# A change to a kernel

A Trainium2 kernel in Tile for eight cores. Each change is traced through the code before it is run; then its result is given, and at the end why.

## The inputs

From the reference program:

~~~python
kernel_name = 'mk_seq_preln_d1_jaxref_r8_15c86d'
~~~

The reference program's inputs, by name, type and shape, before any split over the cores:

~~~text
L0_attn_x: bfloat16 [32, 256, 128]
L0_attn_W_hg: bfloat16 [384, 128]
L0_attn_b_hg: bfloat16 [384]
L0_attn_W_out: bfloat16 [128, 192]
L0_attn_b_out: bfloat16 [128]
L0_attn_h0: bfloat16 [192]
L0_ffn_ln1_g: bfloat16 [128]
L0_ffn_ln1_b: bfloat16 [128]
L0_ffn_ln2_g: bfloat16 [128]
L0_ffn_ln2_b: bfloat16 [128]
L0_ffn_Wq: bfloat16 [128, 128]
L0_ffn_Wk: bfloat16 [128, 128]
L0_ffn_Wv: bfloat16 [128, 128]
L0_ffn_Wo: bfloat16 [128, 128]
L0_ffn_Wg: bfloat16 [128, 8]
L0_ffn_W1: bfloat16 [8, 128, 512]
L0_ffn_b1: bfloat16 [8, 512]
L0_ffn_W2: bfloat16 [8, 512, 128]
L0_ffn_b2: bfloat16 [8, 128]
~~~

## The kernel

This version passes the check below. Lines that stand in the diff are not repeated here, as marked.

~~~python
# ... lines 1 to 3 stand in the diff
F16 = mybir.dt.float16
BF = mybir.dt.bfloat16
U16 = mybir.dt.uint16
ACT = mybir.ActivationFunctionType
# ... lines 8 to 319 stand in the diff
~~~

## The check

Each version is built for the chip and then run in the instruction-level simulator with its race detector on. The run must end, and the outputs must be finite and agree with the reference within bounds. A version can fail by a data race, a semaphore race, a deadlock, NaN or inf, wrong values, a read of memory that it has not written, or a refusal by the build. The simulator fills memory that was never written with NaN and refuses most reads of bytes that still belong to an earlier tile. Tile gives a tile its slot at its first write; tiles of one tag take their slots in the order in which the code first writes them, while other ready work may be reordered; a deadlock over slots is found when the kernel is built.

## Change 1, to the kernel above

~~~diff
--- before.py
+++ after.py
@@ -1,3 +1,4 @@
+import heapq
 import math
 from concourse import mybir
 F32 = mybir.dt.float32
@@ -8,312 +9,394 @@
 ALU = mybir.AluOpType
 AX = mybir.AxisListType
 EPS = 1e-5
+NS = 4
+SC = 1.0 / math.sqrt(8.0)
 def input_shard_spec():
     return {"L0_attn_x": (("core_a", "core_b", "hbm"), None, None)}
+def weave(streams):
+    heap = [(t0, i, g) for i, (t0, g) in enumerate(streams)]
+    heapq.heapify(heap)
+    while heap:
+        t, i, g = heapq.heappop(heap)
+        try:
+            dt = next(g)
+        except StopIteration:
+            continue
+        heapq.heappush(heap, (t + dt, i, g))
 def kernel(tc, ins, outs):
     nc = tc.nc
     ins = {k: v[:] for k, v in ins.items()}
     x = ins["L0_attn_x"]
     out = outs[0][:]
-    NS = 4
+    V, S, G, T = nc.vector, nc.scalar, nc.gpsimd, nc.tensor
     with (
         tc.sbuf_pool(name="cst", bufs=1) as cst,
         tc.sbuf_pool(name="wk", bufs=2) as wk,
-        tc.sbuf_pool(name="pp", bufs=3) as pp,
+        tc.sbuf_pool(name="pp", bufs=4) as pp,
         tc.psum_pool(name="big", bufs=2) as big,
-        tc.psum_pool(name="sm", bufs=4) as sm,
+        tc.psum_pool(name="pa", bufs=2) as pa,
+        tc.psum_pool(name="pcp", bufs=1) as pcp,
+        tc.psum_pool(name="pst", bufs=1) as pst,
     ):
-        xs = []
-        for s in range(NS):
-            t = cst.tile([128, 2, 128], BF, name=f"x{s}")
-            nc.sync.dma_start(out=t[:], in_=x[s].rearrange("(p j) d -> p j d", j=2))
-            xs.append(t)
+        xs = [cst.tile([128, 2, 128], BF, name=f"x{s}") for s in range(NS)]
         whg = cst.tile([96, 4, 128], BF, name="whg")
-        nc.scalar.dma_start(out=whg[:], in_=ins["L0_attn_W_hg"].rearrange("(c p) d -> p c d", p=96))
         bhg = cst.tile([96, 4], BF, name="bhg")
         h0 = cst.tile([96, 2], BF, name="h0")
         wout = cst.tile([128, 192], BF, name="wout")
+        vecs = cst.tile([128, 4], BF, name="vecs")
+        wq4 = cst.tile([128, 4, 128], BF, name="wq4")
+        wg = cst.tile([128, 8], BF, name="wg")
+        w1 = cst.tile([128, 8, 512], BF, name="w1")
+        b1 = cst.tile([1, 4096], BF, name="b1")
+        b2 = cst.tile([8, 128], BF, name="b2")
+        w2 = cst.tile([128, 8, 4, 128], BF, name="w2")
+        woT = cst.tile([97, 2, 128], BF, name="woT")
+        nc.sync.dma_start(out=xs[0][:], in_=x[0].rearrange("(p j) d -> p j d", j=2))
+        nc.scalar.dma_start(out=whg[:], in_=ins["L0_attn_W_hg"].rearrange("(c p) d -> p c d", p=96))
         nc.scalar.dma_start(out=wout[:], in_=ins["L0_attn_W_out"])
+        S.preload_act_table(ACT.Exp)
         with nc.allow_non_contiguous_dma("tiny vectors"):
-            nc.scalar.dma_start(out=bhg[:], in_=ins["L0_attn_b_hg"].rearrange("(c p) -> p c", p=96))
-            nc.scalar.dma_start(out=h0[:], in_=ins["L0_attn_h0"].rearrange("(c p) -> p c", p=96))
-            vecs = cst.tile([128, 4], BF, name="vecs")
+            nc.sync.dma_start(out=bhg[:], in_=ins["L0_attn_b_hg"].rearrange("(c p) -> p c", p=96))
+            nc.sync.dma_start(out=h0[:], in_=ins["L0_attn_h0"].rearrange("(c p) -> p c", p=96))
+            nc.sync.dma_start(out=woT[96:97, 1, :], in_=ins["L0_attn_b_out"].unsqueeze(0))
+            for s in range(1, NS):
+                nc.sync.dma_start(out=xs[s][:], in_=x[s].rearrange("(p j) d -> p j d", j=2))
             for i, n in enumerate(["L0_ffn_ln1_g", "L0_ffn_ln1_b", "L0_ffn_ln2_g", "L0_ffn_ln2_b"]):
-                nc.gpsimd.dma_start(out=vecs[:, i : i + 1], in_=ins[n].unsqueeze(1))
-        wq4 = cst.tile([128, 4, 128], BF, name="wq4")
+                nc.sync.dma_start(out=vecs[:, i : i + 1], in_=ins[n].unsqueeze(1))
         for i, n in enumerate("qkvo"):
             nc.sync.dma_start(out=wq4[:, i, :], in_=ins["L0_ffn_W" + n])
-        wg = cst.tile([128, 8], BF, name="wg")
+        nc.sync.dma_start(out=w1[:], in_=ins["L0_ffn_W1"].rearrange("e d f -> d e f"))
+        nc.sync.dma_start(out=b1[:], in_=ins["L0_ffn_b1"].rearrange("e f -> (e f)").unsqueeze(0))
         nc.sync.dma_start(out=wg[:], in_=ins["L0_ffn_Wg"])
-        w1 = cst.tile([128, 8, 512], BF, name="w1")
-        nc.sync.dma_start(out=w1[:], in_=ins["L0_ffn_W1"].rearrange("e d f -> d e f"))
-        b1 = cst.tile([1, 4096], BF, name="b1")
-        nc.sync.dma_start(out=b1[:], in_=ins["L0_ffn_b1"].rearrange("e f -> (e f)").unsqueeze(0))
-        b2 = cst.tile([8, 128], BF, name="b2")
         nc.sync.dma_start(out=b2[:], in_=ins["L0_ffn_b2"])
-        w2 = cst.tile([128, 8, 4, 128], BF, name="w2")
         nc.sync.dma_start(out=w2[:], in_=ins["L0_ffn_W2"].rearrange("e (p c) d -> p e c d", c=4))
+        nhalf = cst.tile([128, 2], F32, name="nhalf")
+        G.memset(nhalf[:], -0.5)
+        mq = cst.tile([96, 1], F32, name="mq")
+        G.memset(mq[:], -0.25)
         idf = cst.tile([128, 128], F32, name="idf")
-        nc.gpsimd.memset(idf[:], 0.0)
-        nc.gpsimd.affine_select(out=idf[:], in_=idf[:], compare_op=ALU.not_equal, fill=1.0, base=0,
-                                pattern=[[-1, 128]], channel_multiplier=1)
+        G.memset(idf[:], 0.0)
+        G.affine_select(out=idf[:], in_=idf[:], compare_op=ALU.not_equal, fill=1.0, base=0,
+                        pattern=[[-1, 128]], channel_multiplier=1)
         ident = cst.tile([128, 128], F16, name="ident")
-        nc.gpsimd.tensor_copy(ident[:], idf[:])
+        G.tensor_copy(ident[:], idf[:])
         identb = cst.tile([128, 128], BF, name="identb")
-        nc.gpsimd.tensor_copy(identb[:], idf[:])
-        nhalf = cst.tile([128, 4], F32, name="nhalf")
-        nc.gpsimd.memset(nhalf[:], -0.5)
+        G.tensor_copy(identb[:], idf[:])
+        n1 = [cst.tile([128, 2, 128], F16, name=f"n1_{i}") for i in range(NS)]
+        n2 = [cst.tile([128, 2, 128], F32, name=f"n2_{i}") for i in range(NS)]
+        vaug = [cst.tile([128, 2, 16, 9], F16, name=f"vaug{i}") for i in range(NS)]
+        hs = [cst.tile([97, 2, 256], F16, name=f"hs{i}") for i in range(NS)]
+        qk = [cst.tile([128, 2, 256], F16, name=f"qk{i}") for i in range(NS)]
+        qm = [cst.tile([128, 4, 256], F16, name=f"qm{i}") for i in range(NS)]
+        x1s = [cst.tile([128, 2, 128], F32, name=f"x1_{i}") for i in range(NS)]
+        x2s = [cst.tile([128, 2, 128], F32, name=f"x2_{i}") for i in range(NS)]
+        mTs = [cst.tile([128, 2, 128], F16, name=f"mT{i}") for i in range(NS)]
+        wts = [cst.tile([128, 2, 8], F32, name=f"wts{i}") for i in range(NS)]
+        acs = [cst.tile([128, 2, 128], F32, name=f"ac{i}") for i in range(NS)]
+        vecf = cst.tile([128, 4], F32, name="vecf")
         hm = cst.tile([128, 4], F32, name="hm")
-        nc.vector.reduce_sum(hm[:], idf[:].rearrange("p (r j d) -> p j r d", r=4, j=4), axis=AX.XY)
-        iota8 = cst.tile([128, 8], F32, name="iota8")
-        nc.gpsimd.iota(iota8[:], pattern=[[1, 8]], base=0, channel_multiplier=0, allow_small_or_imprecise_dtypes=True)
+        iota8 = cst.tile([128, 2, 8], F32, name="iota8")
         e127 = cst.tile([1, 128], F16, name="e127")
-        nc.gpsimd.memset(e127[:], 0.0)
-        nc.gpsimd.memset(e127[:, 127:128], 1.0)
-        vecf = cst.tile([128, 4], F32, name="vecf")
-        nc.vector.tensor_copy(vecf[:], vecs[:])
-        n1 = [cst.tile([128, 2, 128], F16, name=f"n1_{i}") for i in range(NS)]
-        n2 = [cst.tile([128, 2, 128], F16, name=f"n2_{i}") for i in range(NS)]
-        for t in n1 + n2:
-            nc.gpsimd.memset(t[:, :, 127:128], 1.0)
-        vaug = [cst.tile([128, 2, 16, 9], F16, name=f"vaug{i}") for i in range(NS)]
-        for t in vaug:
-            nc.gpsimd.memset(t[:, :, :, 8:9], 1.0)
-        hs = [cst.tile([97, 2, 256], F16, name=f"hs{i}") for i in range(NS)]
-        for t in hs:
-            nc.gpsimd.memset(t[96:97, :, :], 1.0)
+        A = cst.tile([128, 128], F16, name="A")
+        A32 = cst.tile([128, 128], F32, name="A32")
+        wg32 = cst.tile([128, 8], F32, name="wg32")
+        w1f = cst.tile([128, 8, 4, 128], F16, name="w1f")
+        wgf = cst.tile([128, 8], F32, name="wgf")
         whc = cst.tile([96, 4, 128], F16, name="whc")
-        for c in range(4):
-            nc.vector.tensor_scalar(whc[:, c, 0:127], whg[:, c, 0:127], whg[:, c, 127:128], 2.0 if c < 2 else 1.0,
-                                    ALU.subtract, ALU.mult)
-        nc.vector.tensor_scalar(whc[:, 0:2, 127], bhg[:, 0:2], 2.0, None, ALU.mult)
-        nc.vector.tensor_copy(whc[:, 2:4, 127], bhg[:, 2:4])
         whT = cst.tile([128, 4, 96], F16, name="whT")
-        pt = sm.tile([128, 4, 96], F16, name="pt", tag="sm")
-        for c in range(4):
-            nc.tensor.transpose(pt[:, c, :], whc[:, c, :], ident[0:96, 0:96])
-        nc.scalar.copy(whT[:], pt[:])
-        woT = cst.tile([97, 2, 128], BF, name="woT")
-        pt2 = sm.tile([96, 2, 128], BF, name="pt2", tag="sm")
-        for c in range(2):
-            nc.tensor.transpose(pt2[:, c, :], wout[:, 96 * c : 96 * c + 96], identb[:])
-        nc.vector.tensor_scalar(woT[0:96], pt2[:], 0.25, None, ALU.mult)
-        nc.gpsimd.memset(woT[96:97, 0, :], 0.0)
-        nc.gpsimd.dma_start(out=woT[96:97, 1, :], in_=ins["L0_attn_b_out"].unsqueeze(0))
-        th0 = cst.tile([96, 2], F32, name="th0")
-        nc.scalar.activation(th0[:], h0[:], ACT.Tanh, scale=0.5)
         h0s = cst.tile([96, 2], F32, name="h0s")
-        nc.vector.scalar_tensor_tensor(h0s[:], h0[:], 2.0, th0[:], ALU.mult, ALU.max)
-        nc.vector.tensor_scalar(h0s[:], h0s[:], 1.0, 2.0, ALU.add, ALU.mult)
+        yo = cst.tile([128, NS, 256], BF, name="yo")
+        every = cst.tile([128, NS, 8, 256], BF, name="every")
+        def cp(eng, o, i):
+            if eng is S:
+                S.copy(o, i)
+            else:
+                eng.tensor_copy(o, i)
+        def prep_gru():
+            G.memset(n1[0][:, :, 127:128], 1.0)
+            yield 1.7
+            for c in (2, 3, 0, 1):
+                V.tensor_scalar(whc[:, c, 0:127], whg[:, c, 0:127], whg[:, c, 127:128], 2.0 if c < 2 else 1.0,
+                                ALU.subtract, ALU.mult)
+            V.tensor_copy(whc[:, 2:4, 127], bhg[:, 2:4])
+            V.tensor_scalar(whc[:, 0:2, 127], bhg[:, 0:2], 2.0, 1.0, ALU.mult, ALU.add)
+            yield 0.5
+            pt = pa.tile([128, 4, 96], F16, name="pt", tag="pa")
+            for c in range(4):
+                T.transpose(pt[:, c, :], whc[:, c, :], ident[0:96, 0:96])
+            S.copy(whT[:], pt[:])
+            yield 0.5
+            pt2 = pst.tile([96, 2, 128], BF, name="pt2", tag="pst")
+            for c in range(2):
+                T.transpose(pt2[:, c, :], wout[:, 96 * c : 96 * c + 96], identb[:])
+            S.mul(woT[0:96], pt2[:], 0.25)
+            G.memset(woT[96:97, 0, :], 0.0)
+            yield 0.2
+            th0 = cst.tile([96, 2], F32, name="th0")
+            S.activation(th0[:], h0[:], ACT.Tanh, scale=0.5)
+            V.scalar_tensor_tensor(h0s[:], h0[:], 2.0, th0[:], ALU.mult, ALU.max)
+            V.tensor_scalar(h0s[:], h0s[:], 1.0, 2.0, ALU.add, ALU.mult)
+            for t in hs:
+                G.memset(t[96:97, :, :], 1.0)
+            yield 0.5
+            V.reduce_sum(hm[:], idf[:].rearrange("p (r j d) -> p j r d", r=4, j=4), axis=AX.XY)
+            V.tensor_copy(vecf[:], vecs[:])
+            for t in n1[1:] + n2:
+                G.memset(t[:, :, 127:128], 1.0)
+            for t in vaug:
+                G.memset(t[:, :, :, 8:9], 1.0)
+        def prep_moe():
+            G.iota(iota8[:], pattern=[[0, 2], [1, 8]], base=0, channel_multiplier=0, allow_small_or_imprecise_dtypes=True)
+            G.memset(e127[:], 0.0)
+            G.memset(e127[:, 127:128], 1.0)
+            um = cst.tile([128, 128], F32, name="um")
+            G.affine_select(out=um[:], in_=idf[:], compare_op=ALU.not_equal, fill=-1.0, base=-127,
+                            pattern=[[0, 128]], channel_multiplier=1)
+            V.tensor_scalar(A32[:], um[:], vecf[:, 2:3], None, ALU.mult)
+            V.tensor_copy(A32[:, 127:128], vecf[:, 3:4])
+            G.tensor_copy(A[:], A32[:])
+            G.tensor_copy(wg32[:], wg[:])
+            yield 2.0
+            pw = pst.tile([128, 8], F32, name="pwg", tag="pst")
+            T.matmul(pw[:], lhsT=A32[:], rhs=wg32[:], start=True, stop=True)
+            V.tensor_copy(wgf[:], pw[:])
+            yield 1.0
+            for e in range(8):
+                pw = pst.tile([128, 512], F32, name="pw", tag="pst")
+                T.matmul(pw[:], lhsT=A[:], rhs=w1[:, e, :], start=True, stop=False)
+                T.matmul(pw[:], lhsT=e127[:], rhs=b1[:, 512 * e : 512 * e + 512], start=False, stop=True)
+                cp(S if e < 6 else V, w1f[:, e].rearrange("d c p -> d p c"), pw[:].rearrange("d (p c) -> d p c", c=4))
+                yield 0.7
         def stats(src, name):
             st = wk.tile([128, 2, 6], F32, name=f"st{name}")
             mv = wk.tile([128, 2, 2], F32, name=f"mv{name}")
             for j in range(2):
-                nc.vector.bn_stats(st[:, j, :], src[:, j, :])
-            for j in range(2):
-                nc.vector.bn_aggr(mv[:, j, :], st[:, j, :])
+                V.bn_stats(st[:, j, :], src[:, j, :])
+            for j in range(2):
+                V.bn_aggr(mv[:, j, :], st[:, j, :])
             return mv
-        x1s, x2s, res, qm, kT = [], [], [], [], []
-        for s in range(NS):
+        def front(s):
+            ev = S if s < 2 else V
             mv = stats(xs[s], "a")
             rs = wk.tile([128, 2], F32, name="rsa")
-            nc.gpsimd.tensor_scalar(rs[:], mv[:, :, 1], EPS, None, ALU.add)
-            nc.gpsimd.tensor_tensor(rs[:], rs[:], nhalf[:, 0:2], ALU.pow)
-            for j in range(2):
-                nc.vector.tensor_scalar(n1[s][:, j, 0:127], xs[s][:, j, 0:127], mv[:, j, 0:1], rs[:, j : j + 1],
-                                        ALU.subtract, ALU.mult)
-            pn = sm.tile([128, 2, 128], F16, name="pn", tag="sm")
-            for j in range(2):
-                nc.tensor.transpose(pn[:, j, :], n1[s][:, j, :], ident[:])
+            V.tensor_scalar(rs[:], mv[:, :, 1], EPS, None, ALU.add)
+            G.tensor_tensor(rs[:], rs[:], nhalf[:], ALU.pow)
+            yield 1.6
+            for j in range(2):
+                V.tensor_scalar(n1[s][:, j, 0:127], xs[s][:, j, 0:127], mv[:, j, 0:1], rs[:, j : j + 1],
+                                ALU.subtract, ALU.mult)
+            yield 0.5
+            pn = pa.tile([128, 2, 128], F16, name="pn", tag="pa")
+            for j in range(2):
+                T.transpose(pn[:, j, :], n1[s][:, j, :], ident[:])
             nT = wk.tile([128, 128, 2], F16, name="nT")
-            nc.vector.tensor_copy(nT[:].rearrange("d p j -> d j p"), pn[:])
-            hg = big.tile([96, 4, 256], F32, name="hg", tag="big")
-            for c in (2, 3, 0, 1):
-                nc.tensor.matmul(hg[:, c, :], lhsT=whT[:, c, :], rhs=nT[:].rearrange("d p j -> d (p j)"), start=True, stop=True)
+            cp(ev, nT[:].rearrange("d p j -> d j p"), pn[:])
+            yield 0.9
+            nTf = nT[:].rearrange("d p j -> d (p j)")
+            hgg = pa.tile([96, 2, 256], F32, name="hgg", tag="pa")
+            for c in range(2):
+                T.matmul(hgg[:, c, :], lhsT=whT[:, 2 + c, :], rhs=nTf, start=True, stop=True)
             tg = wk.tile([96, 2, 256], F16, name="tg")
-            nc.scalar.activation(tg[:], hg[:, 2:4, :], ACT.Tanh, scale=0.5)
+            S.activation(tg[:], hgg[:], ACT.Tanh, scale=0.5)
+            hgh = pa.tile([96, 2, 256], F32, name="hgh", tag="pa")
+            for c in range(2):
+                T.matmul(hgh[:, c, :], lhsT=whT[:, c, :], rhs=nTf, start=True, stop=True)
             th = wk.tile([96, 2, 256], F16, name="th")
-            nc.scalar.activation(th[:], hg[:, 0:2, :], ACT.Tanh, scale=0.25)
+            S.activation(th[:], hgh[:], ACT.Tanh, scale=0.25, bias=mq[:])
+            yield 1.2
+            z2 = wk.tile([96, 2, 256], F16, name="z2")
+            V.tensor_scalar(z2[:], tg[:], 1.0, None, ALU.add)
             ca = wk.tile([96, 2, 256], F16, name="ca")
-            nc.vector.tensor_scalar(ca[:], tg[:], -0.5, 0.5, ALU.mult, ALU.add)
-            z2 = wk.tile([96, 2, 256], F16, name="z2")
-            nc.vector.tensor_scalar(z2[:], tg[:], 1.0, None, ALU.add)
+            V.tensor_scalar(ca[:], tg[:], -0.5, 0.5, ALU.mult, ALU.add)
+            yield 0.4
             u = wk.tile([96, 2, 256], F16, name="u")
-            nc.vector.tensor_tensor(u[:], hg[:, 0:2, :], th[:], ALU.max)
+            V.scalar_tensor_tensor(u[:], th[:], 1.0, hgh[:], ALU.add, ALU.max)
+            yield 0.7
             cb = wk.tile([96, 2, 256], F16, name="cb")
-            nc.vector.scalar_tensor_tensor(cb[:], u[:], 1.0, z2[:], ALU.add, ALU.mult)
+            V.tensor_mul(cb[:], u[:], z2[:])
+            yield 0.4
             for c in range(2):
-                nc.vector.tensor_tensor_scan(hs[s][0:96, c, :], ca[:, c, :], cb[:, c, :], h0s[:, c : c + 1], ALU.mult, ALU.add)
-            py = sm.tile([128, 2, 128], F32, name="py", tag="sm")
-            for j in range(2):
-                nc.tensor.matmul(py[:, j, :], lhsT=hs[s][:, 0, j::2], rhs=woT[:, 0, :], start=True, stop=False)
-                nc.tensor.matmul(py[:, j, :], lhsT=hs[s][:, 1, j::2], rhs=woT[:, 1, :], start=False, stop=True)
-            x1 = cst.tile([128, 2, 128], F32, name=f"x1_{s}")
-            nc.vector.tensor_add(x1[:], py[:], xs[s][:])
-            x1s.append(x1)
+                V.tensor_tensor_scan(hs[s][0:96, c, :], ca[:, c, :], cb[:, c, :], h0s[:, c : c + 1], ALU.mult, ALU.add)
+                yield 0.65
+            py = pa.tile([128, 2, 128], F32, name="py", tag="pa")
+            for j in range(2):
+                T.matmul(py[:, j, :], lhsT=hs[s][:, 0, j::2], rhs=woT[:, 0, :], start=True, stop=False)
+                T.matmul(py[:, j, :], lhsT=hs[s][:, 1, j::2], rhs=woT[:, 1, :], start=False, stop=True)
+            x1 = x1s[s]
+            V.tensor_add(x1[:], py[:], xs[s][:])
+            yield 0.9
             mv = stats(x1, "b")
-            r = wk.tile([128, 4], F32, name="rb")
-            nc.gpsimd.tensor_scalar(r[:, 0:2], mv[:, :, 1], EPS, None, ALU.add)
-            nc.gpsimd.tensor_scalar(r[:, 2:4], mv[:, :, 1], 1.0 + EPS, EPS * EPS, ALU.mult, ALU.add)
-            nc.gpsimd.tensor_tensor(r[:], r[:], nhalf[:], ALU.pow)
+            r2 = wk.tile([128, 2], F32, name="r2")
+            V.tensor_scalar(r2[:], mv[:, :, 1], 1.0 + EPS, EPS * EPS, ALU.mult, ALU.add)
+            G.tensor_tensor(r2[:], r2[:], nhalf[:], ALU.pow)
+            yield 1.6
             nh = wk.tile([128, 2, 128], F16, name="nh")
             for j in range(2):
-                nc.vector.tensor_scalar(nh[:, j, :], x1[:, j, :], mv[:, j, 0:1], r[:, 2 + j : 3 + j], ALU.subtract, ALU.mult)
-            x2 = cst.tile([128, 2, 128], F32, name=f"x2_{s}")
-            for j in range(2):
-                nc.gpsimd.tensor_scalar(x2[:, j, :], x1[:, j, :], mv[:, j, 0:1], r[:, j : j + 1], ALU.subtract, ALU.mult)
-            x2s.append(x2)
-            ph = sm.tile([128, 2, 128], F16, name="ph", tag="sm")
-            for j in range(2):
-                nc.tensor.transpose(ph[:, j, :], nh[:, j, :], ident[:])
+                V.tensor_scalar(nh[:, j, :], x1[:, j, :], mv[:, j, 0:1], r2[:, j : j + 1], ALU.subtract, ALU.mult)
+            yield 0.5
+            ph = pa.tile([128, 2, 128], F16, name="ph", tag="pa")
+            for j in range(2):
+                T.transpose(ph[:, j, :], nh[:, j, :], ident[:])
             hT = wk.tile([128, 2, 128], F16, name="hT")
-            nc.vector.tensor_scalar(hT[:], ph[:], vecf[:, 0:1], vecf[:, 1:2], ALU.mult, ALU.add)
+            V.tensor_scalar(hT[:], ph[:], vecf[:, 0:1], vecf[:, 1:2], ALU.mult, ALU.add)
+            yield 0.8
             hTf = hT[:].rearrange("d j p -> d (j p)")
-            pq = sm.tile([128, 2, 256], F32, name="pq", tag="sm")
-            nc.tensor.matmul(pq[:, 0, :], lhsT=wq4[:, 0, :], rhs=hTf, start=True, stop=True)
-            nc.tensor.matmul(pq[:, 1, :], lhsT=wq4[:, 1, :], rhs=hTf, start=True, stop=True)
-            qT = wk.tile([128, 256], F16, name="qT")
-            nc.vector.tensor_copy(qT[:], pq[:, 0, :])
-            qms = cst.tile([128, 4, 256], F16, name=f"qm{s}")
+            pq = pa.tile([128, 2, 256], F32, name="pq", tag="pa")
+            T.matmul(pq[:, 0, :], lhsT=wq4[:, 0, :], rhs=hTf, start=True, stop=True)
+            T.matmul(pq[:, 1, :], lhsT=wq4[:, 1, :], rhs=hTf, start=True, stop=True)
+            cp(ev, qk[s][:], pq[:])
+            yield 1.0
             for j in range(4):
-                nc.vector.tensor_scalar(qms[:, j, :], qT[:], hm[:, j : j + 1], None, ALU.mult)
-            qm.append(qms)
-            ks = wk.tile([128, 1], F32, name="ks")
-            nc.vector.reduce_sum(ks[:], pq[:, 1, :], axis=AX.X)
-            nc.vector.tensor_scalar(ks[:], ks[:], 1.0 / 256, None, ALU.mult)
-            kTt = cst.tile([128, 256], F16, name=f"kT{s}")
-            nc.vector.tensor_scalar(kTt[:], pq[:, 1, :], ks[:], None, ALU.subtract)
-            kT.append(kTt)
-            pv = sm.tile([128, 2, 128], F32, name="pv", tag="sm")
-            for j in range(2):
-                nc.tensor.matmul(pv[:, j, :], lhsT=hT[:, j, :], rhs=wq4[:, 2, :], start=True, stop=True)
-            nc.vector.tensor_copy(vaug[s][:, :, :, 0:8], pv[:].rearrange("p j (h d) -> p j h d", d=8))
-        A = cst.tile([128, 128], F16, name="A")
-        um = cst.tile([128, 128], F32, name="um")
-        nc.gpsimd.affine_select(out=um[:], in_=idf[:], compare_op=ALU.not_equal, fill=-1.0, base=-127,
-                                pattern=[[0, 128]], channel_multiplier=1)
-        nc.vector.tensor_scalar(A[:], um[:], vecf[:, 2:3], None, ALU.mult)
-        nc.vector.tensor_copy(A[:, 127:128], vecf[:, 3:4])
-        w1f = cst.tile([128, 8, 4, 128], F16, name="w1f")
-        for e in range(8):
-            pw = sm.tile([128, 512], F32, name="pw", tag="sm")
-            nc.tensor.matmul(pw[:], lhsT=A[:], rhs=w1[:, e, :], start=True, stop=False)
-            nc.tensor.matmul(pw[:], lhsT=e127[:], rhs=b1[:, 512 * e : 512 * e + 512], start=False, stop=True)
-            nc.vector.tensor_copy(w1f[:, e].rearrange("d c p -> d p c"), pw[:].rearrange("d (p c) -> d p c", c=4))
-        wgf = cst.tile([128, 8], F16, name="wgf")
-        pw = sm.tile([128, 8], F32, name="pwg", tag="sm")
-        nc.tensor.matmul(pw[:], lhsT=A[:], rhs=wg[:], start=True, stop=True)
-        nc.vector.tensor_copy(wgf[:], pw[:])
-        SC = 1.0 / math.sqrt(8.0)
-        acc, n2T, wts = [], [], []
-        for s in range(NS):
-            pc = sm.tile([128, 2, 16, 9], F32, name="pc", tag="sm")
+                V.tensor_scalar(qm[s][:, j, :], qk[s][:, 0, :], hm[:, j : j + 1], None, ALU.mult)
+            pv = pa.tile([128, 2, 128], F32, name="pv", tag="pa")
+            for j in range(2):
+                T.matmul(pv[:, j, :], lhsT=hT[:, j, :], rhs=wq4[:, 2, :], start=True, stop=True)
+            cp(ev, vaug[s][:, :, :, 0:8], pv[:].rearrange("p j (h d) -> p j h d", d=8))
+            yield 0.9
+            r1 = wk.tile([128, 2], F32, name="r1")
+            G.tensor_scalar(r1[:], mv[:, :, 1], EPS, None, ALU.add)
+            G.tensor_tensor(r1[:], r1[:], nhalf[:], ALU.pow)
+            for j in range(2):
+                G.tensor_scalar(x2s[s][:, j, :], x1[:, j, :], mv[:, j, 0:1], r1[:, j : j + 1], ALU.subtract, ALU.mult)
+        pcs = {}
+        def attn(s):
+            pc = pcp.tile([128, 2, 16, 9], F32, name="pc", tag="pcp")
+            pcs[s] = pc
+            pend = None
+            def pvmm(heads, p):
+                for i, h in enumerate(heads):
+                    for qt in range(2):
+                        for kt in range(2):
+                            T.matmul(pc[:, qt, h, :], lhsT=p[:, i, kt, 128 * qt : 128 * qt + 128],
+                                     rhs=vaug[s][:, kt, h, :], start=(kt == 0), stop=(kt == 1))
             for hp in range(8):
                 sc = big.tile([128, 2, 2, 256], F32, name="sc", tag="big")
-                heads = [(hp % 4) + 4 * (2 * (hp // 4)), (hp % 4) + 4 * (2 * (hp // 4) + 1)]
+                heads = [(hp % 4) + 8 * (hp // 4), (hp % 4) + 8 * (hp // 4) + 4]
                 for i, h in enumerate(heads):
                     r, j = h // 4, h % 4
                     for kt in range(2):
-                        nc.tensor.matmul(sc[:, i, kt, :], lhsT=kT[s][32 * r : 32 * r + 32, 128 * kt : 128 * kt + 128],
-                                         rhs=qm[s][32 * r : 32 * r + 32, j, :], start=True, stop=True)
+                        T.matmul(sc[:, i, kt, :], lhsT=qk[s][32 * r : 32 * r + 32, 1, 128 * kt : 128 * kt + 128],
+                                 rhs=qm[s][32 * r : 32 * r + 32, j, :], start=True, stop=True)
                 p = pp.tile([128, 2, 2, 256], BF, name="p")
-                nc.scalar.activation(p[:], sc[:], ACT.Exp, scale=SC)
-                for i, h in enumerate(heads):
-                    for qt in range(2):
-                        for kt in range(2):
-                            nc.tensor.matmul(pc[:, qt, h, :], lhsT=p[:, i, kt, 128 * qt : 128 * qt + 128],
-                                             rhs=vaug[s][:, kt, h, :], start=(kt == 0), stop=(kt == 1))
+                S.activation(p[:], sc[:], ACT.Exp, scale=SC)
+                if pend is not None:
+                    pvmm(*pend)
+                pend = (heads, p)
+                yield 0.92
+            pvmm(*pend)
+        def post(s):
+            pc = pcs[s]
             rec = wk.tile([128, 2, 16], F32, name="rec")
-            nc.vector.reciprocal(rec[:], pc[:, :, :, 8])
+            V.reciprocal(rec[:], pc[:, :, :, 8])
             cx = wk.tile([128, 2, 16, 8], F16, name="cx")
-            nc.vector.tensor_tensor(cx[:], pc[:, :, :, 0:8], rec[:].unsqueeze(3).to_broadcast([128, 2, 16, 8]), ALU.mult)
-            pcT = sm.tile([128, 2, 128], F16, name="pcT", tag="sm")
-            for j in range(2):
-                nc.tensor.transpose(pcT[:, j, :], cx[:, j].rearrange("p h d -> p (h d)"), ident[:])
+            V.tensor_tensor(cx[:], pc[:, :, :, 0:8], rec[:].unsqueeze(3).to_broadcast([128, 2, 16, 8]), ALU.mult)
+            yield 1.0
+            pcT = pst.tile([128, 2, 128], F16, name="pcT", tag="pst")
+            for j in range(2):
+                T.transpose(pcT[:, j, :], cx[:, j].rearrange("p h d -> p (h d)"), ident[:])
             cT = wk.tile([128, 2, 128], F16, name="cT")
-            nc.vector.tensor_copy(cT[:], pcT[:])
-            po = sm.tile([128, 2, 128], F32, name="po", tag="sm")
-            for j in range(2):
-                nc.tensor.matmul(po[:, j, :], lhsT=cT[:, j, :], rhs=wq4[:, 3, :], start=True, stop=True)
+            V.tensor_copy(cT[:], pcT[:])
+            yield 0.7
+            po = pst.tile([128, 2, 128], F32, name="po", tag="pst")
+            for j in range(2):
+                T.matmul(po[:, j, :], lhsT=cT[:, j, :], rhs=wq4[:, 3, :], start=True, stop=True)
             x3 = wk.tile([128, 2, 128], F32, name="x3")
-            nc.vector.tensor_add(x3[:], po[:], x2s[s][:])
+            V.tensor_add(x3[:], po[:], x2s[s][:])
+            yield 0.8
             mv = stats(x3, "c")
             rs = wk.tile([128, 2], F32, name="rsc")
-            nc.gpsimd.tensor_scalar(rs[:], mv[:, :, 1], EPS, None, ALU.add)
-            nc.gpsimd.tensor_tensor(rs[:], rs[:], nhalf[:, 0:2], ALU.pow)
-            for j in range(2):
-                nc.vector.tensor_scalar(n2[s][:, j, 0:127], x3[:, j, 0:127], mv[:, j, 0:1], rs[:, j : j + 1],
-                                        ALU.subtract, ALU.mult)
-            pm = sm.tile([128, 2, 128], F16, name="pm", tag="sm")
-            for j in range(2):
-                nc.tensor.transpose(pm[:, j, :], n2[s][:, j, :], ident[:])
-            mT = cst.tile([128, 2, 128], F16, name=f"mT{s}")
-            nc.vector.tensor_copy(mT[:], pm[:])
-            n2T.append(mT)
-            pl = sm.tile([128, 2, 8], F32, name="pl", tag="sm")
-            for j in range(2):
-                nc.tensor.matmul(pl[:, j, :], lhsT=mT[:, j, :], rhs=wgf[:], start=True, stop=True)
+            V.tensor_scalar(rs[:], mv[:, :, 1], EPS, None, ALU.add)
+            G.tensor_tensor(rs[:], rs[:], nhalf[:], ALU.pow)
+            yield 1.6
+            for j in range(2):
+                V.tensor_scalar(n2[s][:, j, 0:127], x3[:, j, 0:127], mv[:, j, 0:1], rs[:, j : j + 1],
+                                ALU.subtract, ALU.mult)
+            G.tensor_tensor(acs[s][:], x3[:], x1s[s][:], ALU.add)
+            yield 0.5
+            pm = pst.tile([128, 2, 128], F32, name="pm", tag="pst")
+            for j in range(2):
+                T.transpose(pm[:, j, :], n2[s][:, j, :], idf[:])
+            n2T = wk.tile([128, 2, 128], F32, name="n2T")
+            V.tensor_copy(n2T[:], pm[:])
+            G.tensor_copy(mTs[s][:], n2T[:])
+            yield 1.0
+            pl = pst.tile([128, 2, 8], F32, name="pl", tag="pst")
+            for j in range(2):
+                T.matmul(pl[:, j, :], lhsT=n2T[:, j, :], rhs=wgf[:], start=True, stop=True)
             lg = wk.tile([128, 2, 8], F32, name="lg")
-            nc.vector.tensor_copy(lg[:], pl[:])
+            V.tensor_copy(lg[:], pl[:])
+            yield 0.6
             mx = wk.tile([128, 2, 8], F32, name="mx")
             ix = wk.tile([128, 2, 8], U16, name="ix")
             for j in range(2):
-                nc.vector.max(mx[:, j, :], lg[:, j, :])
-                nc.vector.max_index(ix[:, j, :], mx[:, j, :], lg[:, j, :])
+                V.max(mx[:, j, :], lg[:, j, :])
+            for j in range(2):
+                V.max_index(ix[:, j, :], mx[:, j, :], lg[:, j, :])
+            dl = wk.tile([128, 2], F32, name="dl")
+            V.tensor_sub(dl[:], mx[:, :, 0], mx[:, :, 1])
+            tw = wk.tile([128, 2], F32, name="tw")
+            S.activation(tw[:], dl[:], ACT.Tanh, scale=0.5)
             ixf = wk.tile([128, 2, 2], F32, name="ixf")
-            nc.vector.tensor_copy(ixf[:], ix[:, :, 0:2])
-            dl = wk.tile([128, 2], F32, name="dl")
-            nc.vector.tensor_sub(dl[:], mx[:, :, 0], mx[:, :, 1])
-            tw = wk.tile([128, 2], F32, name="tw")
-            nc.scalar.activation(tw[:], dl[:], ACT.Tanh, scale=0.5)
+            V.tensor_copy(ixf[:], ix[:, :, 0:2])
+            m1 = wk.tile([128, 2, 8], F32, name="m1")
+            m2 = wk.tile([128, 2, 8], F32, name="m2")
+            V.tensor_tensor(m1[:], iota8[:], ixf[:, :, 0:1].to_broadcast([128, 2, 8]), ALU.is_equal)
+            V.tensor_tensor(m2[:], iota8[:], ixf[:, :, 1:2].to_broadcast([128, 2, 8]), ALU.is_equal)
+            yield 0.8
             w12 = wk.tile([128, 2, 2], F32, name="w12")
-            nc.vector.tensor_scalar(w12[:, :, 0], tw[:], 0.5, 0.5, ALU.mult, ALU.add)
-            nc.vector.tensor_scalar(w12[:, :, 1], tw[:], -0.5, 0.5, ALU.mult, ALU.add)
-            w = cst.tile([128, 2, 8], F32, name=f"wts{s}")
-            wb = wk.tile([128, 8], F32, name="wb")
-            for j in range(2):
-                nc.vector.tensor_scalar(wb[:], iota8[:], ixf[:, j, 0:1], w12[:, j, 0:1], ALU.is_equal, ALU.mult)
-                nc.vector.tensor_scalar(w[:, j, :], iota8[:], ixf[:, j, 1:2], w12[:, j, 1:2], ALU.is_equal, ALU.mult)
-                nc.vector.tensor_add(w[:, j, :], w[:, j, :], wb[:])
-            wts.append(w)
+            V.tensor_scalar(w12[:, :, 0], tw[:], 0.5, 0.5, ALU.mult, ALU.add)
+            V.tensor_scalar(w12[:, :, 1], tw[:], -0.5, 0.5, ALU.mult, ALU.add)
+            V.tensor_mul(m1[:], m1[:], w12[:, :, 0:1].to_broadcast([128, 2, 8]))
+            V.tensor_mul(m2[:], m2[:], w12[:, :, 1:2].to_broadcast([128, 2, 8]))
+            V.tensor_add(wts[s][:], m1[:], m2[:])
             wh = wk.tile([128, 2, 8], F16, name="wh")
-            nc.vector.tensor_copy(wh[:], w[:])
-            pwt = sm.tile([8, 2, 128], F16, name="pwt", tag="sm")
-            for j in range(2):
-                nc.tensor.transpose(pwt[:, j, :], wh[:, j, :], ident[:])
+            V.tensor_copy(wh[:], wts[s][:])
+            yield 0.8
+            pwt = pst.tile([8, 2, 128], F16, name="pwt", tag="pst")
+            for j in range(2):
+                T.transpose(pwt[:, j, :], wh[:, j, :], ident[:])
             wT = wk.tile([8, 2, 128], F16, name="wT")
-            nc.vector.tensor_copy(wT[:], pwt[:])
-            pb = sm.tile([128, 2, 128], F32, name="pb", tag="sm")
-            for j in range(2):
-                nc.tensor.matmul(pb[:, j, :], lhsT=wT[:, j, :], rhs=b2[:], start=True, stop=True)
-            ac = cst.tile([128, 2, 128], F32, name=f"ac{s}")
-            nc.gpsimd.tensor_tensor(ac[:], x3[:], x1s[s][:], ALU.add)
-            nc.vector.tensor_add(ac[:], pb[:], ac[:])
-            acc.append(ac)
-        yo = cst.tile([128, NS, 256], BF, name="yo")
-        every = cst.tile([128, NS, 8, 256], BF, name="every")
-        for s in range(NS):
-            ac = acc[s]
+            V.tensor_copy(wT[:], pwt[:])
+            yield 0.6
+            pb = pst.tile([128, 2, 128], F32, name="pb", tag="pst")
+            for j in range(2):
+                T.matmul(pb[:, j, :], lhsT=wT[:, j, :], rhs=b2[:], start=True, stop=True)
+            V.tensor_add(acs[s][:], pb[:], acs[s][:])
+        def moe(s):
+            ac = acs[s]
+            pend = None
+            def second(e, h1):
+                y2 = pa.tile([128, 2, 128], F32, name="y2", tag="pa")
+                for j in range(2):
+                    for c in range(4):
+                        T.matmul(y2[:, j, :], lhsT=h1[:, c, 128 * j : 128 * j + 128], rhs=w2[:, e, c, :],
+                                 start=(c == 0), stop=(c == 3))
+                for j in range(2):
+                    dst = yo[:, s, 128 * j : 128 * j + 128] if e == 7 else ac[:, j, :]
+                    V.scalar_tensor_tensor(dst, y2[:, j, :], wts[s][:, j, e : e + 1], ac[:, j, :], ALU.mult, ALU.add)
             for e in range(8):
                 ph1 = big.tile([128, 4, 256], F32, name="ph1", tag="big")
                 for c in range(4):
-                    nc.tensor.matmul(ph1[:, c, :], lhsT=w1f[:, e, c, :], rhs=n2T[s][:].rearrange("d j p -> d (j p)"),
-                                     start=True, stop=True)
+                    T.matmul(ph1[:, c, :], lhsT=w1f[:, e, c, :], rhs=mTs[s][:].rearrange("d j p -> d (j p)"),
+                             start=True, stop=True)
                 h1 = pp.tile([128, 4, 256], F16, name="h1")
-                nc.scalar.activation(h1[:], ph1[:], ACT.Gelu_apprx_tanh)
-                y2 = sm.tile([128, 2, 128], F32, name="y2", tag="sm")
-                for j in range(2):
-                    for c in range(4):
-                        nc.tensor.matmul(y2[:, j, :], lhsT=h1[:, c, 128 * j : 128 * j + 128], rhs=w2[:, e, c, :],
-                                         start=(c == 0), stop=(c == 3))
-                for j in range(2):
-                    dst = yo[:, s, 128 * j : 128 * j + 128] if e == 7 else ac[:, j, :]
-                    nc.vector.scalar_tensor_tensor(dst, y2[:, j, :], wts[s][:, j, e : e + 1], ac[:, j, :], ALU.mult, ALU.add)
+                S.activation(h1[:], ph1[:], ACT.Gelu_apprx_tanh)
+                if pend is not None:
+                    second(*pend)
+                pend = (e, h1)
+                yield 1.05
+            second(*pend)
             with tc.collective(replica_groups=[list(range(8))], shared_outs=[every[:, s]], sems=1) as cc:
                 (recv,) = cc.sems
                 inc = cc.remote_dma_broadcast_einops(every[:, s], yo[:, s, :], remote_sem=recv, repeat="R p f -> S p R f")
                 cc.wait_inc(recv, inc, acquire=[every[:, s]])
-            nc.sync.dma_start(
-                out=out.rearrange("(r s) (p j) d -> s p r (j d)", s=NS, j=2)[s],
-                in_=every[:, s],
-            )
+            nc.sync.dma_start(out=out.rearrange("(r s) (p j) d -> s p r (j d)", s=NS, j=2)[s], in_=every[:, s])
+            yield 0.0
+        E0 = 16.0
+        streams = [(0.0, prep_gru()), (0.0, front(0)), (2.0, front(1)), (E0 - 5, front(2)), (E0 + 2, front(3)),
+                   (9.5, prep_moe())]
+        for s in range(NS):
+            streams.append((E0 + 7.4 * s, attn(s)))
+            streams.append((E0 + 7.4 * (s + 1) + 0.1, post(s)))
+            streams.append((E0 + 7.4 * 4 + 0.2 + 8.4 * s, moe(s)))
+        weave(streams)
~~~

### Trace

1. The diff, hunk by hunk.
 - Imports and helpers: `heapq`, `weave`, and module constants `NS`, `SC`.
 - Pools: `pp` goes 3 to 4. PSUM `sm` (4) becomes `pa` (2), `pcp` (1) and `pst` (1).
 - Loads move between queues; `S.preload_act_table(ACT.Exp)` and `mq` are new.
 - Persistent tiles are hoisted; `n2` and `wgf` become F32; `qk` replaces `qT` and `kT`.
 - `prep_gru` and `prep_moe` are generators; the bias column gains +1; `A32` and `wg32` are new.
 - `front`: `hg` splits into `hgg` and `hgh`; `u` and `cb` are rewritten; the mean of k is no longer subtracted.
 - `attn`: the p·v matmuls lag one trip. `post`: F32 routing and masks on `[128,2,8]`. `moe`: the second matmuls lag one trip; the collective keeps its lines.
 - `streams` gives start times.

2. PSUM space. `sc` and `ph1` hold 1024 F32 = 4096 bytes, two banks, with two slots: 4 banks. `hgg`, `hgh` and `pq` hold 2048 bytes; `pa` takes 2 banks. `pc` has 288 F32 = 1152 bytes: 1 bank. `pst`'s largest, `pw`, is 2048 bytes: 1 bank. 4+2+1+1 = 8, exactly the 8 banks that the Trainium skill's PSUM page gives. No matmul crosses a bank.

3. SBUF. Large persistent tiles: `every` 16384, `w1`, `b1`, `w2`, `w1f` and `qm` 8192 each, six tile sets of 4096 and smaller ones, about 105 KiB. `wk` adds roughly 25 KiB and `pp` 4×4096 = 16 KiB. That is far below 208 KiB.

4. Does trace order let a read precede its writer? `prep_gru` runs at 0, 1.7, 2.2, 2.7, 2.9 and 3.4. `front(0)` runs at 0, 1.6, 2.1, 3.0, 4.2, 4.6, 5.3, 5.7 and on to about 12.7. At time 0 `prep_gru` has the lower index, so `n1[0]` column 127 is set before the transpose at 2.1. `whT` is written at 2.2 and read at 3.0. `h0s` and row 96 of `hs` come at 2.9, ahead of the scan at 5.7. `woT` rows 0–95 come at 2.7; row 96 comes from a memset for c=0 and a DMA for c=1. `front(1)` starts at 2.0, writes `n1[1]` at 3.6 and transposes at 4.1; its column 127 was set at 3.4. `hm`, `vecf` and the ones of `vaug` also date from 3.4, before `hT` near 10.

5. `prep_moe` begins at 9.5, after `vecf`. It writes `A32`, column 127, then `A`; `wgf` at 11.5 and `w1f` from 12.5 to about 17.4. First readers are `post(0)` after 23.5 and `moe(0)` at 45.8. `attn(0)` at 16 follows `front(0)`; `front(2)` ends about 23.7 before `attn(2)` at 30.8; `front(3)` ends about 30.7 before `attn(3)` at 38.2.

6. Does the single `pcp` slot trap `post(s)`? `attn(0)` yields eight times 0.92, so its last `pvmm` is traced at 23.36. `post(0)` reads `pc` at 23.5 in `rec` and `cx`, before its first yield. `attn(1)` calls `pcp.tile` at 23.4, but its first trip has `pend` None; the first write is at 24.32. Both reads of the old tile therefore precede the new tile's first write, and its release waits for nothing later. The middle and last starts repeat this with a period of 7.4: the last `pvmm` of `attn(3)` at 45.56, `post(3)` at 45.7.

7. `pst` with one slot: `post(0)` ends near 31.9 while `post(1)` starts at 30.9. Each of `pcT`, `po`, `pm`, `pl`, `pwt`, `pb`, `pw`, `pwg` and `pt2` is written and read to its end between two yields. No other stream can put a `pst` tile between, so no cycle forms.

8. `pa` with two slots: only `hgh` crosses a yield. `front(0)` writes it at 3.0 and last reads it at `u`, 4.6. Between, `front(1)` writes `pn` at 4.1, which can use the slot of `hgg`; `front(1)` writes its own `hgg` at 5.0. For `front(3)` the interval is 21.0 to 22.6, where `front(2)` has `pq`, copied at once. The reader `u` needs only `th` and `hgh`, so its slot always comes free.

9. `wk` with two slots: `mvb` lives from its stats to the end of `front`. Writes fall near 7.9, 9.9, 18.9 and 25.9; the third follows the ends at 12.7 and 14.7, the fourth likewise. At most two `post` streams overlap. `p` holds two live tiles of four, `h1` the same.

10. Accumulation. In `pc`, kt=0 starts and kt=1 follows at once; a start clears has_written bits of the bank, but no other group there is open. `y2` finishes four c matmuls before its second j. In `sc`, head i owns a full bank: `[2,256]` F32 is 2048 bytes. The two row groups thus write separate banks.

11. Arithmetic. `hgh` is 2h+1; `scale=0.25` with `mq` −0.25 gives tanh(h/2). `u` = max(tanh+1, 2h+1) equals the old u+1, so `cb` is unchanged. Dropping k's mean adds to each query's scores one constant, cancelled by column 8; does Exp overflow? q and k come from a normalised `hT` and the score is scaled by 1/√8, so moderate values are expected. `(hp % 4) + 8 * (hp // 4)` matches the old head list: hp 0 gives 0 and 4, hp 5 gives 9 and 13, hp 7 gives 11 and 15.

12. Operands. F32 transposes use `idf` with F32 `pm`; `pl` and `pwg` pair F32 with F32. GpSimd touches SBUF only: `mTs` is copied from `n2T`, not `pm`. `u` takes one PSUM input. The iota step of 0 fills two copies of 0..7. The masks multiply by `w12` per j, and the sum equals the old weights.

13. The end. The final trip of `moe(0)` falls near 54.2, about when `moe(1)` starts; either order leaves `second` for e=7 before the collective, since both lie in one stretch without a yield. `yo[:, s]` is complete there, and the store follows `wait_inc`. `weave` breaks ties by i, so generators are never compared.

14. Weighing: the riskiest new access is the overwrite of the only `pc` slot, closed by `post(s)` reading it at 23.5 before the write at 24.32. The remaining doubt is numerical range and the builder's acceptance of `preload_act_table`; no fault was found, so the forecast is a pass.

Verdict before the run: it passes the check (chance of passing: 83 in 100).

### Result

The version passed the check.

## Why change 1 passed

A near version read memory that it had not written, or went out of bounds:

~~~text
concourse.bass_interp.WorkerFailure: Worker process crashed during simulation: 1 (exit code 1), 2 (exit code 1), 3 (exit code 1), 4 (exit code 1), 5 (exit code 1), 6 (exit code 1), 7 (exit code 1), 8 (exit code 1)
Worker 1 raised RuntimeError: Attempt to read data for sbuf tensor whT_221 (id: 81) accessed memory that's uninitialized
(The other workers' errors are in this exception's `raised`, and on stderr.)
~~~

From that version to this one:

~~~diff
--- before.py
+++ after.py
@@ -115,5 +115,5 @@
         def prep_gru():
             G.memset(n1[0][:, :, 127:128], 1.0)
-            yield 2.5
+            yield 1.7
             for c in (2, 3, 0, 1):
                 V.tensor_scalar(whc[:, c, 0:127], whg[:, c, 0:127], whg[:, c, 127:128], 2.0 if c < 2 else 1.0,
@@ -121,5 +121,5 @@
             V.tensor_copy(whc[:, 2:4, 127], bhg[:, 2:4])
             V.tensor_scalar(whc[:, 0:2, 127], bhg[:, 0:2], 2.0, 1.0, ALU.mult, ALU.add)
-            yield 1.0
+            yield 0.5
             pt = pa.tile([128, 4, 96], F16, name="pt", tag="pa")
             for c in range(4):
@@ -132,5 +132,5 @@
             S.mul(woT[0:96], pt2[:], 0.25)
             G.memset(woT[96:97, 0, :], 0.0)
-            yield 0.5
+            yield 0.2
             th0 = cst.tile([96, 2], F32, name="th0")
             S.activation(th0[:], h0[:], ACT.Tanh, scale=0.5)
~~~

Generators interleave here, so the order in which code is traced comes from the `yield` numbers through `weave`, not from the text. The pair that the near version breaks is `T.matmul(hgg[:, c, :], lhsT=whT[:, 2 + c, :], rhs=nTf` in `front(0)` and its writer `S.copy(whT[:], pt[:])` in `prep_gru`. Tile tracks dependencies through earlier accesses, so a read traced before its only write has no writer to wait for.

`front(0)` reaches that matmul at 1.6 + 0.5 + 0.9 = 3.0. With `yield 1.7` and `yield 0.5`, `prep_gru` traces the copy at 2.2, so the read waits for it. In the near version `yield 2.5` and `yield 1.0` put the copy at 3.5, after the read at 3.0. Its message names exactly that tile: `whT_221` "accessed memory that's uninitialized". The reading instruction is not printed, but the only reads of `whT` traced before 3.5 are the `hgg` and `hgh` matmuls of `front(0)` at 3.0; `front(1)` reaches its own at 5.0.

The rule comes from the code (`weave` resumes the smallest time) and the message. Two other close orders hold in the passing version: `n1[1]` column 127 is set at 3.4 and transposed at 4.1 (the near version's delays put that memset at 5.0, a second reversed pair, which the message shown does not name), and `pc` is read by `post(0)` at 23.5 before `attn(1)` first writes the single slot at 24.32.

The trace in hindsight. The forecast was right. Step 4 decided it: it placed the `whT` write at 2.2 and its read at 3.0, the very order that the near version reversed. Step 14 still named the `pc` slot as the riskiest access; the near run shows the narrow `whT` margin of 0.8, and column 127 of `n1[1]` has only 0.7. Step 3's "about 105 KiB" is loose: the printed shapes of the persistent tiles sum to about 98 KiB, which leaves its conclusion unchanged.

Step 13 is false in "The final trip of `moe(0)` falls near 54.2": the trip e=7 runs at 45.8 + 7 × 1.05 = 53.15, and 54.2 is the resumption that runs `second` and the collective. Its conclusion stands.

The pass settles, for the build and simulator, the doubts left in steps 11 and 14: Exp stayed finite on these inputs, and `preload_act_table` was accepted. A chip run: not run.

To carry over. When straight-line kernel code is split into generators ordered by yield times, add up the times for each shared tile and check that its writer is traced before its first reader; shifting one delay can reverse them.
